# A change to a kernel

A Trainium2 kernel in raw Bass. Each change is traced through the code before it is run; then its result is given, and at the end why.

## The inputs

From the reference program:

~~~python
kernel_name = 'mk_recurrent_d2_jaxref_r8_7bb7ac'
~~~

The reference program's inputs, by name, type and shape:

~~~text
L0_attn_x: float32 [2, 1024, 128]
L0_attn_Wqkv: float32 [128, 384]
L0_attn_bqkv: float32 [384]
L0_attn_Wproj: float32 [128, 128]
L0_attn_bproj: float32 [128]
L0_ffn_norm_gamma: float32 [128]
L0_ffn_slot_norm_gamma: float32 [128]
L0_ffn_slot_embeds: float32 [8, 64, 128]
L0_ffn_w1: float32 [8, 128, 512]
L0_ffn_b1: float32 [8, 512]
L0_ffn_w2: float32 [8, 512, 128]
L0_ffn_b2: float32 [8, 128]
L1_attn_w_qkv: float32 [384, 128]
L1_attn_b_qkv: float32 [384]
L1_attn_w_out: float32 [128, 128]
L1_attn_b_out: float32 [128]
L1_ffn_wg: float32 [128, 16]
L1_ffn_bg: float32 [16]
L1_ffn_w1: float32 [16, 128, 32]
L1_ffn_b1: float32 [16, 32]
L1_ffn_w2: float32 [16, 32, 128]
L1_ffn_b2: float32 [16, 128]
L1_ffn_gamma: float32 [128]
L1_ffn_beta: float32 [128]
~~~

## The kernel

This version passes the check below. Parts that the changes do not touch are left out, as marked.

~~~python
from contextlib import ExitStack
import concourse.bass as bass
import numpy as np
# ... lines 4 to 9 stand in the diff
AX = mybir.AxisListType
P = 128
B, T, E = 2, 1024, 128
NT = B * T // P
TB = T // P
H, D = 16, 8
HG = 4
# ... lines 17 to 31 stand in the diff
LN_EPS = 1e-5
NE0, SL0, HID0 = 8, 64, 512
# ... lines 34 to 43 left out
UNITS, STEP = [], []
for half in range(2):
    first = 4 * half
# ... lines 47 to 50 left out
    STEP.append((len(UNITS), 4, half, [first], (0,)))
    UNITS += [[(first, h, q, 512, 0)] for h in range(HG)]
# ... lines 53 to 59 stand in the diff
HALF_END = [max(n for n in range(NS) if STEP[n][2] == half) for half in range(2)]
PATTERN = [[(i, 0, 512)] for i in (4, 5, 6, 7)] + [
# ... lines 62 to 64 left out
NM = 2 * len(PATTERN)
def place(step, head, j):
    first, count = STEP[step][0], STEP[step][1]
    for u in range(first, first + count):
        for piece in UNITS[u]:
            if piece[0] == j and piece[1] == head:
                return u, piece
# ... lines 72 to 78 stand in the diff
    "xT": (0.46, "A", (("ACT", 0.6),)), "v": (0.9, "A", (("ACT", 0.6),)), "qk": (0.88, "D", (("DVE", 2.25),)),
    "xrT": (0.46, "A", (("ACT", 0.6),)), "embT": (0.46, "A", (("ACT", 0.6),)),
# ... lines 81 to 87 left out
    "stat": (0, "", (("DVE", 2.8),)), "embstat": (0, "", (("DVE", 9.5),)),
    "emb": (0, "", (("POOL", 6.0),)),
# ... lines 90 to 100 stand in the diff
def cost(what):
    kind, arg = what[0], what[1:]
# ... lines 103 to 116 left out
def needs(what):
    kind, arg = what[0], what[1:]
    L, c = (arg + (0, 0))[:2]
# ... lines 120 to 124 left out
    if kind == "norm":
        return [("root", L, c)]
# ... lines 127 to 142 stand in the diff
        return [("norm", 0, L, 3)]
    if kind == "xrT":
# ... lines 145 to 204 left out
        return [("z", L, 3)]
    if kind == "lnroot":
# ... lines 207 to 235 stand in the diff
    if kind == "out":
        return [("pvout", n, u)] + ([("heads",) + divmod(n // GB - 1, 2)] if n >= GB else [])
# ... lines 238 to 249 left out
def streams():
    made = []
    for L in range(2):
# ... lines 253 to 259 stand in the diff
    made.append([("lt", u) for u in range(B * NB0)])
    made.append([("diag", u) for u in range(B * NB0)])
    made.append([w for u in range(B * NB0) for w in (("disp", u, 0), ("disp", u, 1), ("slot", u, 0), ("slot", u, 1))])
# ... lines 263 to 272 left out
        w for k in range(ROUNDS) for w in (("count", k), ("total", k))] + [("limit",), ("offs",)])
    made.append([("hid1", c, f) for c in range(4) for f in range(FC1)])
# ... lines 275 to 281 stand in the diff
    made.append([("mask", n, s) for n in groups for s in range(NS) if STEP[s][4]])
    made.append([("pv", n, s) for n in groups for s in range(NS)])
# ... lines 284 to 290 left out
def schedule():
    rows = streams()
    price, tail, users, follows = {}, {}, {}, {}
    for row in rows:
        for k, what in enumerate(row):
            price[what] = cost(what)
            follows[what] = row[k + 1] if k + 1 < len(row) else None
            for w in needs(what):
                users.setdefault(w, []).append(what)
# ... lines 300 to 305 stand in the diff
        if follows[what]:
            ends.append(max([pe] + [us for _, us in takers]) + tail[follows[what]])
        return max(ends, default=0.0)
    stack = list(price)
    while stack:
        what = stack[-1]
        left = [w for w in users.get(what, []) + [follows[what]] * bool(follows[what]) if w not in tail]
        if left:
            stack += left
# ... lines 315 to 321 stand in the diff
    waiting = [row[::-1] for row in rows]
    tiling, burst = None, None
    while any(waiting):
        ready = []
        for row in waiting:
            if not row or any(w not in done for w in needs(row[-1])):
                continue
            what = row[-1]
            kind = what[0]
# ... lines 331 to 342 stand in the diff
            placed = max(idle, key=lambda r: tail[r[1]])
# ... lines 344 to 350 stand in the diff
        kind = what[0]
        pe, ring, takers = price[what]
# ... lines 353 to 363 left out
        done[what] = end
        if kind in GELU:
# ... lines 366 to 368 left out
CELL, UNIT, NTH = {}, {}, {}
for what in ORDER:
    if cost(what)[1] == "A":
        CELL[what] = len(CELL)
    elif cost(what)[1] == "D":
        UNIT[what] = len(UNIT)
    NTH[what] = 1 + sum(w[0] == what[0] for w in NTH)
def summed(n, step):
    return n * NS + step + 1
def refine(eng, own, src, guess, work):
    for _ in range(3):
        own.link(eng.tensor_tensor(work, guess, guess, ALU.mult))
        own.link(eng.tensor_tensor(work, work, src, ALU.mult))
        own.link(eng.tensor_scalar(work, work, -0.5, 1.5, ALU.mult, ALU.add))
        own.link(eng.tensor_tensor(guess, guess, work, ALU.mult))
def normalise(eng, src, dst, mv, scale, tiles):
    for t in tiles:
        last = eng.tensor_scalar(dst[:, t, :], src[:, t, :], mv[:, t, 0:1], scale[:, t:t + 1], ALU.subtract, ALU.mult)
    return last
class Chain:
    def __init__(self, eng, sem):
        self.eng, self.sem, self.n = eng, sem, 0
    def link(self, ins):
        self.n += 1
        ins.then_inc(self.sem, 1)
        self.eng.wait_ge(self.sem, self.n)
def wait(eng, sem, value):
    if not isinstance(value, int) or value > 0:
        eng.wait_ge(sem, value)
def block_kernel(nc, a, out):
    ctx = ExitStack()
    with ctx:
        def sb(name, shape, dt=F32):
# ... lines 402 to 409 stand in the diff
        rot = sb("rot", [P, 2, T])
        gate = sb("gate", [P, NT, E])
        ident = sb("ident", [P, P])
        identb = sb("identb", [P, P], BF16)
        maskq = sb("maskq", [P, P], BF16)
        stat = sb("stat", [P, 7, 16])
        root = sb("root", [P, 2, 3, NT])
        eroot = sb("eroot", [P, 3, NB0])
        mv = sb("mv", [P, NT, 2])
# ... lines 419 to 422 left out
        wv = sb("wv", [P, E])
        wp = sb("wp", [P, E])
# ... lines 425 to 438 stand in the diff
        attT = sb("attT", [P, 2, BANK])
        outT = sb("outT", [P, 2, BANK])
# ... lines 441 to 448 stand in the diff
        pick = sb("pick", [P, 4])
# ... lines 450 to 456 stand in the diff
        slotsT = F[:, 6144:7168].rearrange("p (b c) -> p b c", b=B)
        semb = F[:, 7168:7680].rearrange("p (k d) -> p k d", k=NB0)
        semT = F[:, 7680:8192]
# ... lines 460 to 473 left out
        before = F[:, 4480:4608]
# ... lines 475 to 486 left out
        ps = ctx.enter_context(nc.psum_tensor("ps", [P, 8, BANK], F32))
        def bank(n):
            return ps[:, n, :]
# ... lines 490 to 493 left out
        s_xin = [sem(f"x_in{c}") for c in range(4)]
        s_ident, s_masks, s_rot = sem("identity_in"), sem("masks_in"), sem("rotation_in")
        s_wA, s_wB, s_bv = sem("projection_weights"), sem("output_weights"), sem("value_bias")
        s_emb_in, s_f0 = sem("slots_in"), sem("soft_weights")
        s_we = [sem(f"expert_weights{s}") for s in range(4)]
        s_f1 = sem("routed_weights")
        s_pad, s_ones = sem("value_padding"), sem("key_ones")
        s_units_full = sem("units_full")
        s_units_read = [sem(f"units_read{s}") for s in range(2)]
# ... lines 503 to 514 stand in the diff
        s_logit, s_es, s_route, s_count = sem("logits"), sem("logit_exps"), sem("route"), sem("count")
        s_limit, s_taken, s_lnstat, s_ln = sem("limit"), sem("taken"), sem("z_moments"), sem("z_scaled")
        s_dve, s_pool = sem("vector_own"), sem("pool_own")
        s_out = sem("out_stored")
        block = ctx.enter_context(nc.Block())
        @block.sync
        def _(sp):
# ... lines 522 to 527 left out
            sp.dma_start(semb, a["slot_emb"]).then_inc(s_emb_in, 16)
            sp.dma_start(gam0[:, :, :], a["gam0"]).then_inc(s_f0, 16)
            sp.dma_start(b1c[:, :, :], a["b1_0"]).then_inc(s_f0, 16)
            sp.dma_start(b2b, a["b2_0"]).then_inc(s_f0, 16)
            for what in ORDER:
                kind, arg = what[0], what[1:]
                if kind == "store":
                    L, c = arg
                    b, half = divmod(c, 2)
# ... lines 537 to 575 stand in the diff
                        sp.wait_ge(s_cells_full, CELL["slot", B * NB0 - 1, 1] + 1)
                    else:
                        sp.wait_ge(s_units_full, UNIT["eo", (e - 4) // 2] + 1)
                    sp.dma_start(w1s[:, e % 4, :], a["w1_0"][:, e, :]).then_inc(s_we[e % 4], 16)
                    sp.dma_start(w2s[:, e % 4], a["w2_0"][:, e]).then_inc(s_we[e % 4], 16)
                elif kind == "ldwA":
                    last = UNIT["qk", 0, 3, 1]
                    sp.wait_ge(s_units_read[last % 2], last // 2 + 1)
# ... lines 584 to 590 left out
                elif kind == "ldf1":
                    sp.wait_ge(s_cells_read, CELL["mix", NT - 1] + 1)
                    for dst, name in ((wg, "wg"), (bgb, "bgb"), (rw1, "rw1"), (rw2, "rw2"), (rb1, "rb1"), (rb2, "rb2"),
                                      (gam1, "gam1"), (bet1, "bet1"), (blocksum, "blocksum"), (before, "before"),
                                      (rank, "rank"), (steps, "steps"), (spread, "spread")):
                        sp.dma_start(dst, a[name]).then_inc(s_f1, 16)
                elif kind == "res":
                    c, = arg
                    b, half = divmod(c, 2)
                    sp.wait_ge(s_added, NTH["add", 1, c])
                    sp.dma_start(out[b, half * BANK:half * BANK + BANK, :].rearrange("(i p) e -> p i e", p=P),
                                 x[:, 4 * c:4 * c + 4, :]).then_inc(s_out, 16)
            sp.wait_ge(s_out, 64)
        @block.gpsimd
# ... lines 605 to 638 stand in the diff
                    refine(pool, own, *(eroot[:, n, :] for n in range(3)))
                    for k in range(NB0):
                        last = pool.tensor_scalar(semb[:, k, :], semb[:, k, :], eroot[:, 1, k:k + 1], None, ALU.mult)
                    own.link(last)
                    pool.tensor_tensor(semb, semb, gam0[:, 1:2, :].to_broadcast([P, NB0, E]), ALU.mult).then_inc(s_emb, 1)
                elif kind == "xr":
# ... lines 645 to 647 left out
                    pool.wait_ge(s_norm, NTH["norm", 0, c, 3])
                    for t in range(4 * c, 4 * c + 4):
                        last = pool.tensor_scalar(xr[:, t, :], xn[:, t, :], root[:, 1, 1, t:t + 1], None, ALU.mult)
# ... lines 651 to 663 stand in the diff
                    slot = first % RING
                    pool.wait_ge(s_cells_read, CELL["exp", n, first + number - 1] + 1)
# ... lines 666 to 668 left out
                                                  channel_multiplier=-1)
                    last.then_inc(s_masked, 1)
# ... lines 671 to 680 stand in the diff
                    if L or b:
                        pool.wait_ge(s_cells_full, CELL[("attT",) + divmod(4 * L + 2 * b - 1, 4)] + 1)
                    pool.tensor_tensor(att[:, :, :, :], raw[:, :, :, :, 0:D].rearrange("p i g h c -> p (i g h) c"),
                                       rden[:, :, :, :].rearrange("p i g h -> p (i g h)").unsqueeze(2).to_broadcast(
                                           [P, TB * GB * HG, D]), ALU.mult).then_inc(s_heads, 1)
# ... lines 686 to 709 left out
        def _(act):
            for dst, name, done in ((ident, "ident", s_ident), (wqk, "wqk0", s_wA), (wv, "wv0", s_wA), (bqk, "bqk0", s_wA),
                                    (identb, "identb", s_masks), (maskq, "maskq", s_masks),
                                    (wp, "wp0", s_wB), (bpb, "bpb0", s_wB), (bv, "bv", s_bv)):
                act.dma_start(dst[:], a[name]).then_inc(done, 16)
            for what in ORDER:
                kind, arg = what[0], what[1:]
                at = 4 + CELL.get(what, 0) % 3
                pair = 2 * (UNIT.get(what, 0) % 2)
                if kind in ("xT", "xrT"):
                    c = arg[-1]
                    act.wait_ge(s_cells_full, CELL[what] + 1)
                    act.activation(xnT[:, BANK * c:BANK * c + BANK], bank(at), ACT.Copy).then_inc(s_cells_read, 1)
# ... lines 723 to 745 stand in the diff
                    act.activation(dispT[:, u % 2, :], two_banks(pair).rearrange("p n c -> p (n c)"), ACT.Exp,
                                   bias=stat[:, 2, u:u + 1], accum_out=stat[:, 3, u:u + 1]
                                   ).then_inc(s_units_read[pair // 2], 1)
                elif kind == "disp":
                    u, half = arg
                    act.wait_ge(s_cells_full, CELL[what] + 1)
                    act.activation(disp[:, u % 2, 4 * half:4 * half + 4, :].rearrange("p i c -> p (i c)"), bank(at), ACT.Copy
                                   ).then_inc(s_cells_read, 1)
                elif kind == "slot":
                    b, k = divmod(arg[0], NB0)
                    first = P * k + SL0 * arg[1]
# ... lines 757 to 800 left out
                elif kind == "hid1":
# ... lines 802 to 805 left out
                    act.activation(rhid[:, FC1 * (c % 2) + f, :], bank(at), ACT.Gelu, bias=rb1[:, f:f + 1]
                                   ).then_inc(s_cells_read, 1)
                elif kind == "exp":
                    n, u = arg
                    act.wait_ge(s_cells_full, CELL[what] + 1)
                    if n * NU + u >= RING:
                        act.wait_ge(s_pv, summed_steps(n * NU + u - RING))
                    act.activation(probs[:, u % RING, :], bank(at), ACT.Exp, scale=SCALE).then_inc(s_cells_read, 1)
                elif kind == "shift":
# ... lines 815 to 821 stand in the diff
                    n, half = arg
                    act.wait_ge(s_pv, summed(n, HALF_END[half]))
                    act.activation(outT[:, half, :], bank(7), ACT.Copy).then_inc(s_outT, 1)
                elif kind == "out":
                    n, half = arg
                    act.wait_ge(s_cells_full, CELL[what] + 1)
                    wait(act, s_heads, n // GB)
# ... lines 829 to 832 left out
        def _(dve):
# ... lines 834 to 844 left out
            def routes(part):
                logit, soft, low, pick1, pick2, tmp = sc
# ... lines 847 to 866 left out
                else:
# ... lines 868 to 872 left out
                    own.link(dve.reciprocal(both, both))
                    own.link(dve.tensor_scalar(both, both, float(B), None, ALU.mult))
# ... lines 875 to 880 stand in the diff
                unit = UNIT.get(what, 0)
                pair = 2 * (unit % 2)
                if kind == "stat":
                    L, c = arg
                    kinds, four = slice(0, 1 if L else 2), slice(4 * c, 4 * c + 4)
                    if L:
                        dve.wait_ge(s_added, NTH["add", 0, c])
# ... lines 888 to 896 left out
                elif kind == "root" and arg[0] == 0:
                    L, c = arg
                    four = slice(4 * c, 4 * c + 4)
                    dve.wait_ge(s_stat, NTH["stat", L, c])
                    refine(dve, own, *(root[:, :, n, four] for n in range(3)))
                elif kind == "norm" and arg[0] == 0:
                    L, c, k = arg
                    normalise(dve, x, xn, mv, root[:, 0, 1, :], range(4 * c + k, 4 * c + k + 1)).then_inc(s_norm, 1)
                elif kind == "qk":
                    L, c, n = arg
# ... lines 907 to 923 stand in the diff
                    own.link(dve.tensor_tensor(eroot[:, 0, :], emv[:, :, 0], emv[:, :, 0], ALU.mult))
                    own.link(dve.tensor_tensor(eroot[:, 0, :], eroot[:, 0, :], emv[:, :, 1], ALU.add))
                    own.link(dve.tensor_scalar(eroot[:, 0, :], eroot[:, 0, :], 1e-24 / E, None, ALU.max))
                    guess(eroot[:, 1, :], eroot[:, 0, :]).then_inc(s_embstat, 1)
                elif kind == "lt":
                    u, = arg
                    dve.wait_ge(s_units_full, unit + 1)
# ... lines 931 to 1035 left out
                elif kind == "max":
                    heads, pattern = 2 * (arg[1] % 2), arg[1] // 2
# ... lines 1038 to 1041 left out
                    dst = maxes[:, heads:heads + 2]
                    if pattern < 4:
                        src, dst = both, dst[:, :, 4 + pattern, 0]
                    elif pattern < 6:
                        i = 2 + 4 * (pattern - 4)
                        src, dst = both.rearrange("p h (n c) -> p h n c", n=2), dst[:, :, i:i + 2, 1]
                    else:
                        src = both.rearrange("p h (n c) -> p h n c", n=4)
                        dst = dst[:, :, 1:TB:2, 2] if pattern == 6 else dst[:, :, 4 * (pattern - 7):4 * (pattern - 7) + 4, 3]
# ... lines 1051 to 1060 left out
        def _(pe):
            def mm(out_, lhsT, rhs, first=True, last=True):
                return pe.matmul(out_, lhsT, rhs, start=first, stop=last)
            for what in ORDER:
                kind, arg = what[0], what[1:]
                cell, unit = CELL.get(what, 0), UNIT.get(what, 0)
                at, pair = 4 + cell % 3, 2 * (unit % 2)
# ... lines 1068 to 1130 left out
                elif kind == "eo":
                    k, = arg
                    pe.wait_ge(s_cells_read, CELL["hid", 2 * k + 1] + 1)
                    for b in range(B):
                        for c in range(HC0):
                            for e in (2 * k, 2 * k + 1):
                                low = SL0 * (e % 2)
# ... lines 1138 to 1200 left out
                elif kind == "hid1":
# ... lines 1202 to 1207 left out
                    last.then_inc(s_cells_full, 1)
                elif kind == "z":
                    c, k = arg
                    pe.wait_ge(s_cells_read, CELL["hid1", c, FC1 - 1] + 1)
                    b, i = divmod(4 * c + k, TB)
                    for f in range(FC1):
                        mm(quarter(pair, 0), rhid[:, FC1 * (c % 2) + f, P * k:P * k + P], rw2[:, f, :], f == 0, False)
                    q, half = divmod(i, 2)
# ... lines 1216 to 1223 stand in the diff
                            mm(bank(pair + k).rearrange("p (n c) -> p n c", n=4), identb[:, :],
# ... lines 1225 to 1254 stand in the diff
                    if diagonal:
                        pe.wait_ge(s_masked, NTH["mask", n, step])
# ... lines 1257 to 1263 stand in the diff
                    n, half = arg
                    pe.wait_ge(s_outT, 2 * n + half + 1)
                    for i in range(4):
                        last = pe.transpose(quarter(at, i), outT[:, half, P * i:P * i + P], ident[:, :])
                    last.then_inc(s_cells_full, 1)
# ... lines 1269 to 1298 left out
    for L in range(2):
# ... lines 1300 to 1345 left out
~~~

## The check

Each version is built for the chip and then run in the instruction-level simulator with its race detector on. The run must end, and the outputs must be finite and agree with the reference within bounds. A version can fail by a data race, a semaphore race, a deadlock, NaN or inf, wrong values, a read of memory that it has not written, or a refusal by the build. The simulator fills memory that was never written with NaN and refuses most reads of bytes that still belong to an earlier tile.

## Change 1, to the kernel above

~~~diff
--- before.py
+++ after.py
@@ -4,6 +4,7 @@
 from concourse import mybir
 F32 = mybir.dt.float32
 BF16 = mybir.dt.bfloat16
+F32R = mybir.dt.float32r
 I32 = mybir.dt.int32
 ALU = mybir.AluOpType
 ACT = mybir.ActivationFunctionType
@@ -17,15 +18,16 @@
 GB = H // HG
 NG = B * GB
 SCALE = float(D) ** -0.5
-TERMS = 9
-KR = TERMS * D
-KM = KR + 2
-MR = 4 * D
+KR = 4 * D
+KM = KR + 3
+TILE = 64
+HALF_MASK = -(1 << 12)
 VC = D + 1
 VP = 32
-QUERY_COPIES = ((0, 0, 2), (2, 0, 3))
-KEY_COPIES = ((0, 0, 3), (3, 0, 2), (5, 1, 1), (6, 0, 1))
+QUERY_COPIES = (slice(0, 4, 2), slice(1, 4, 2))
+KEY_COPIES = (slice(0, 2), slice(2, 4))
 STORES = 16 * (len(QUERY_COPIES) + len(KEY_COPIES))
+LOADED = 3
 NEG = -1.0e30
 FLOOR = -3.0e38
 BANK = 512
@@ -53,7 +55,7 @@
     STEP.append((len(UNITS), 4, half, [first + 1, first + 3], (0, 384)))
     UNITS += [[(first + 1, h, q + 128, 384, 0), (first + 3, h, q + 384, 128, 384)] for h in range(HG)]
     STEP.append((len(UNITS), 2, half, [first + 2], (0, 256)))
-    UNITS += [[(first + 2, h, q + 256, 256, 0), (first + 2, h + 1, q + 256, 256, 256)] for h in (0, 2)]
+    UNITS += [[(first + 2, h, q + 256, 256, 0), (first + 2, h + 2, q + 256, 256, 256)] for h in range(2)]
 NU = len(UNITS)
 RING = NU // 3
 NS = len(STEP)
@@ -72,7 +74,7 @@
 def summed_steps(unit):
     n, u = divmod(unit, NU)
     return n * NS + next(k for k in range(NS) if u < STEP[k][0] + STEP[k][1]) + 1
-HOP, TILING, COLUMN, COLUMN4, LAND, SLACK = 0.2, 0.1, 0.000425, 0.0017, 4.0, 0.0
+HOP, TILING, COLUMN, COLUMN4, LAND, FIRST = 0.2, 0.1, 0.000425, 0.0017, 4.0, 3.0
 ENGINES = ("PE", "ACT", "DVE", "POOL", "SP")
 GELU = ("hid", "hid1")
 COST = {
@@ -90,11 +92,11 @@
     "diag": (0, "", (("DVE", 0.2), ("POOL", 2.0))), "rs": (0, "", (("DVE", 0.2),)), "heads": (0, "", (("DVE", 1.0), ("POOL", 2.0))),
     "routes": (0, "", (("DVE", 2.3),)), "count": (0, "", (("DVE", 1.7),)), "limit": (0, "", (("DVE", 2.2),)),
     "lnstat": (0, "", (("DVE", 2.8),)), "lnroot": (0, "", (("POOL", 2.4),)), "ln": (0, "", (("POOL", 1.6),)), "top": (0, "", (("DVE", 0.3), ("POOL", 0.5))),
-    "high": (0, "", (("ACT", 0.63),)), "middle": (0, "", (("ACT", 0.63),)), "silu": (0, "", (("ACT", 3.7),)),
+    "high": (0, "", (("DVE", 0.5),)), "silu": (0, "", (("ACT", 3.7),)),
     "es": (0, "", (("ACT", 0.4),)), "pvout": (0, "", (("ACT", 0.6),)),
-    "sum": (0, "", (("POOL", 1.27),)), "left": (0, "", (("POOL", 1.16),)), "low": (0, "", (("POOL", 1.16),)),
-    "xr": (0, "", (("POOL", 3.7),)), "vg": (0, "", (("POOL", 0.46),)), "add": (0, "", (("POOL", 2.6),)),
-    "store": (0, "", (("SP", 4.0),)), "ldmax": (0, "", (("SP", 1.3),)), "ldexp": (0, "", (("SP", 4.0),)),
+    "sum": (0, "", (("POOL", 1.27),)), "low": (0, "", (("POOL", 1.16),)),
+    "xr": (0, "", (("POOL", 3.7),)), "add": (0, "", (("POOL", 2.6),)),
+    "store": (0, "", (("SP", 2.4),)), "ld": (0, "", (("SP", 2.4),)),
     "ldw": (0, "", (("SP", 1.3),)), "ldwA": (0, "", (("SP", 2.0),)), "ldwB": (0, "", (("SP", 2.0),)),
     "ldf1": (0, "", (("SP", 8.0),)), "res": (0, "", (("SP", 0.7),)),
 }
@@ -127,16 +129,17 @@
     if kind == "xT":
         return [("norm", L, c, 3)]
     if kind == "v":
-        return [("xT", L, c)] + ([("vg", 4 * (c // 2) + 3), ("ldwA",)] if L else [])
+        return [("xT", L, c)] + ([("pv", GB * (c // 2) + GB - 1, NS - 1), ("ldwA",)] if L else [])
     if kind == "qk":
-        before = (L, c - 1) if c else (L - 1, 3)
-        return [("v", L, c)] + ([("low",) + before + (arg[2],)] if before[0] >= 0 else [])
+        before = c - 2 if c >= 2 else c + 2
+        made = [("store", L if c >= 2 else L - 1, before)] if L or c >= 2 else []
+        return [("v", L, c)] + made + ([("sum", L, c - 1, arg[2])] if c else [("sum", L - 1, 3, arg[2])] if L else [])
     if kind == "sum":
         return [("qk",) + arg]
     if kind == "high":
-        return [("sum",) + arg] + ([("store", L, c - 2)] if c >= 2 else [("store", 0, c + 2)] if L else [])
-    if kind in ("left", "middle", "low"):
-        return [({"left": "high", "middle": "left", "low": "middle"}[kind],) + arg]
+        return [("sum",) + arg]
+    if kind == "low":
+        return [("high",) + arg]
     if kind == "store":
         return [("low", L, c, 0), ("low", L, c, 1)]
     if kind == "xr":
@@ -207,29 +210,25 @@
         return [("lnstat", L)]
     if kind == "ln":
         return [("lnroot", L)]
-    if kind == "ldmax":
+    if kind == "ld":
         return [("store", n // NG, 2 * (n // GB % 2) + 1), ("store", n // NG, 2 * (n // GB % 2))] + (
-            [("max", n - 2, NM - 1)] if n >= 2 else [])
-    if kind == "ldexp":
-        return [("ldmax", n)] + ([("exp", n - 2, NU - 1)] if n >= 2 else [])
-    if kind == "vg":
-        return [("v", n // NG, 2 * (n // GB % 2) + k) for k in range(2)] + ([("pv", n - 2, NS - 1)] if n >= 2 else [])
+            [("max", n - LOADED, NM - 1), ("exp", n - LOADED, NU - 1)] if n >= LOADED else [])
     if kind == "max":
-        return [("ldmax", n)]
+        return [("ld", n)]
     if kind == "top":
-        return [("max", n, NM - 1)] + ([("shift", n - 1)] if n else [])
+        return [("max", n, NM - 1)] + ([("shift", n - 2)] if n >= 2 else [])
     if kind == "shift":
-        return [("top", n)] + ([("exp", n - 2, NU - 1)] if n >= 2 else []) + ([("exp", n - 1, 0)] if n else [])
+        return [("top", n)] + ([("exp", n - 1, 0)] if n else [])
     if kind == "exp":
         unit = n * NU + u - RING
-        return ([("shift", n), ("ldexp", n)] if u == 0 else []) + (
+        return ([("shift", n)] if u == 0 else []) + (
             [("pv",) + divmod(summed_steps(unit) - 1, NS)] if unit >= 0 else [])
     if kind == "mask":
         return [("exp", n, STEP[u][0] + STEP[u][1] - 1)]
     if kind == "pv":
         start = u in (0, HALF_END[0] + 1)
         return [("mask", n, u) if STEP[u][4] else ("exp", n, STEP[u][0] + STEP[u][1] - 1)] + (
-            [("vg", n)] if u == 0 else []) + (
+            [("v", n // NG, 2 * (n // GB % 2) + k) for k in range(2)] if u == 0 else []) + (
             [("pvout", n, 0) if u else ("pvout", n - 1, 1)] if start and (n or u) else [])
     if kind == "pvout":
         return [("pv", n, HALF_END[u])] + ([("out", n - 1, u)] if n else [])
@@ -253,7 +252,7 @@
         for c in range(4):
             made.append([("stat", L, c), ("root", L, c)] + [("norm", L, c, k) for k in range(4)] + [
                 ("xT", L, c), ("v", L, c), ("qk", L, c, 0), ("qk", L, c, 1)])
-            made += [[(kind, L, c, n) for kind in ("sum", "high", "left", "middle", "low")] for n in range(2)]
+            made += [[(kind, L, c, n) for kind in ("sum", "high", "low")] for n in range(2)]
         made.append([("store", L, c) for c in range(4)])
     made += [[("xr", c), ("xrT", c)] for c in range(4)]
     made.append([("embstat",), ("emb",), ("embT",)])
@@ -275,7 +274,7 @@
     made.append([("z", c, k) for c in range(4) for k in range(4)])
     made += [[("lnstat", c), ("lnroot", c)] + [("ln", c, k) for k in range(4)] for c in range(4)]
     groups = range(2 * NG)
-    made += [[("ldmax", n) for n in groups], [("ldexp", n) for n in groups], [("vg", n) for n in groups]]
+    made += [[("ld", n) for n in groups]]
     made.append([w for n in groups for w in [("max", n, u) for u in range(NM)] + [("top", n)]])
     made.append([("shift", n) for n in groups])
     made.append([("exp", n, u) for n in groups for u in range(NU)])
@@ -300,6 +299,8 @@
     def lasts(what):
         pe, ring, takers = price[what]
         return pe + sum(us + HOP for _, us in takers) + (LAND if takers and takers[0][0] == "SP" or what[0] == "shift" else 0.0)
+    def first(what):
+        return "PE" if price[what][0] else price[what][2][0][0]
     def behind(what):
         pe, ring, takers = price[what]
         ends = [lasts(what) + tail[w] for w in users.get(what, ())]
@@ -315,7 +316,7 @@
         else:
             tail[what] = behind(what)
             stack.pop()
-    order, done = [], {}
+    order, done, last = [], {}, {what: takers[-1][0] if takers else "PE" for what, (_, _, takers) in price.items()}
     clock = dict.fromkeys(ENGINES, 0.0)
     size = {"A": 3, "D": 2}
     rings = {"A": [0.0] * 3, "D": [0.0] * 2}
@@ -331,12 +332,14 @@
             if burst and kind != burst and (kind == "exp" or kind in GELU or kind in ("silu", "es", "lt", "lg")):
                 continue
             pe, ring, takers = price[what]
-            at = max([done[w] + HOP for w in needs(what)], default=0.0)
+            at = max([done[w] + (HOP if pe or takers[0][0] != last[w] else 0.0) for w in needs(what)], default=0.0)
+            if kind == "stat" and not what[1]:
+                at = FIRST + what[2]
             if ring:
                 at = max(at, rings[ring][-size[ring]] + HOP)
             ready.append((at, what, row))
         now = [r for r in ready if r[0] <= clock["PE"]]
-        idle = [r for r in now if not price[r[1]][0] and clock[price[r[1]][2][0][0]] <= clock["PE"] + SLACK]
+        idle = [r for r in now if not price[r[1]][0] and clock[price[r[1]][2][0][0]] <= clock["PE"]]
         turn = max(now, key=lambda r: tail[r[1]], default=None)
         fed = [r for r in now if price[r[1]][0]]
         if idle:
@@ -344,7 +347,7 @@
         elif turn:
             placed = turn if not fed or not price[turn[1]][0] else max(fed, key=lambda r: tail[r[1]])
         else:
-            placed = min(ready, key=lambda r: (r[0], -tail[r[1]]))
+            placed = min(ready, key=lambda r: (max(r[0], clock[first(r[1])]), -tail[r[1]]))
         at, what, row = placed
         row.pop()
         order.append(what)
@@ -402,8 +405,8 @@
             return ctx.enter_context(nc.sbuf_tensor(name, shape, dt))
         def sem(name):
             return ctx.enter_context(nc.semaphore(name))
-        q_dram = [nc.dram_tensor(f"q_thirds{n}", [B, 5, D, H, T], BF16, kind="Internal").ap() for n in range(2)]
-        k_dram = [nc.dram_tensor(f"k_thirds{n}", [B, 7, D, H, T], BF16, kind="Internal").ap() for n in range(2)]
+        q_dram = [nc.dram_tensor(f"q_halves{n}", [B, 4, D, H, T], F32, kind="Internal").ap() for n in range(2)]
+        k_dram = [nc.dram_tensor(f"k_halves{n}", [B, 4, D, H, T], F32, kind="Internal").ap() for n in range(2)]
         x = sb("x", [P, NT, E])
         xn = sb("xn", [P, NT, E])
         xnT = sb("xnT", [P, NT * P])
@@ -425,14 +428,11 @@
         bqk = sb("bqk", [P, 2])
         bv = sb("bv", [P, 2])
         bpb = sb("bpb", [P, E])
-        rope = sb("rope", [P, 2, 2, BANK])
-        third = sb("third", [P, 2, 2, 3, BANK], BF16)
-        qmx = sb("qmx", [P, 2, T], BF16)
-        kmx = sb("kmx", [P, 2, T], BF16)
-        qop = sb("qop", [P, 2, HG, T], BF16)
-        kop = sb("kop", [P, 2, HG, T], BF16)
+        rope = sb("rope", [P, 2, BANK])
+        halves = sb("halves", [P, 2, 2, 2, BANK])
+        qop = sb("qop", [P, LOADED, 2, T])
+        kop = sb("kop", [P, LOADED, 2, T])
         vals = sb("vals", [P, B, TB, H, VC])
-        vgrp = sb("vgrp", [P, 2, TB, HG, VP])
         probs = sb("probs", [P, RING, BANK])
         raw = sb("raw", [P, TB, GB, HG, VC])
         att = sb("att", [P, TB, GB * HG, D])
@@ -441,8 +441,8 @@
         rden = sb("rden", [P, TB, GB, HG])
         maxes = sb("maxes", [P, HG, TB, 4])
         top = sb("top", [P, 2, HG, TB])
-        shift = sb("shift", [P, 2, HG, TB], BF16)
-        shiftT = sb("shiftT", [2 * HG * TB, P], BF16)
+        shift = sb("shift", [P, 2, 2, 2, 2, TB], BF16)
+        shiftT = sb("shiftT", [2 * HG * TB, P])
         gam0 = sb("gam0", [P, 2, E])
         b1c = sb("b1c", [P, NE0, HC0])
         count = sb("count", [P, 3])
@@ -450,7 +450,7 @@
         chosen = sb("chosen", [P, 1], I32)
         tried = sb("tried", [P, 3], I32)
         need = sb("need", [P, 1])
-        F = sb("F", [P, 9984])
+        F = sb("F", [P, 9728])
         xr = F[:, 0:2048].rearrange("p (t e) -> p t e", t=NT)
         dispT = F[:, 2048:4096].rearrange("p (r t) -> p r t", r=2)
         disp = F[:, 4096:6144].rearrange("p (r i c) -> p r i c", r=2, i=TB)
@@ -503,12 +503,11 @@
         s_cells_full, s_cells_read = sem("cells_full"), sem("cells_read")
         s_stat, s_norm, s_xr = sem("row_moments"), sem("normed"), sem("soft_xr")
         s_embstat, s_emb = sem("slot_moments"), sem("soft_emb")
-        s_summed, s_high, s_left, s_middle, s_low = (sem(w) for w in ("summed", "high", "less_high", "middle", "low"))
+        s_summed, s_high, s_low = sem("summed"), sem("high"), sem("low")
         s_stored = [sem(f"stored{r}") for r in range(2)]
-        s_mload = [sem(f"max_operands{r}") for r in range(2)]
-        s_xload = [sem(f"exp_operands{r}") for r in range(2)]
-        s_shift_in = [sem(f"shift_in{r}") for r in range(2)]
-        s_vgrp, s_rowtop, s_top, s_masked, s_pv = sem("group_values"), sem("row_tops"), sem("shift_ready"), sem("diagonal_masked"), sem("values_summed")
+        s_load = [sem(f"operands{r}") for r in range(LOADED)]
+        s_shift_in = [sem(f"shift_in{r}") for r in range(LOADED)]
+        s_clear, s_rowtop, s_top, s_masked, s_pv = sem("sums_cleared"), sem("row_tops"), sem("shift_ready"), sem("diagonal_masked"), sem("values_summed")
         s_outT, s_rden, s_heads, s_added = sem("sums_copied"), sem("denominators"), sem("heads_normalised"), sem("x_added")
         s_colmax, s_colsum, s_diag, s_rowmax, s_rsum = sem("column_max"), sem("column_sum"), sem("column_scaled"), sem("row_max"), sem("row_scale")
         s_silu = sem("gate_ready")
@@ -537,39 +536,30 @@
                     span = slice(half * BANK, half * BANK + BANK)
                     for n, dram, copies in ((0, q_dram[L], QUERY_COPIES), (1, k_dram[L], KEY_COPIES)):
                         sp.wait_ge(s_low, NTH["low", L, c, n])
-                        for a0, first, number in copies:
-                            sp.dma_start(dram[b, a0:a0 + number, :, :, span].rearrange("a d h t -> (d h) a t"),
-                                         third[:, half, n, first:first + number, :]).then_inc(s_stored[half], 16)
-                elif kind == "ldmax":
+                        for places in copies:
+                            sp.dma_start(dram[b, places, :, :, span].rearrange("a d h t -> (d h) a t"),
+                                         halves[:, half, n, :, :]).then_inc(s_stored[half], 16)
+                elif kind == "ld":
                     n, = arg
-                    L, b, heads = n // NG, n // GB % 2, slice(n % GB * HG, n % GB * HG + HG)
+                    r, L, b = n % LOADED, n // NG, n // GB % 2
                     for half in range(2):
                         sp.wait_ge(s_stored[half], STORES * (2 * L + b + 1))
-                    if n >= 2:
-                        sp.wait_ge(s_units_full, UNIT["max", n - 2, NM - 1] + 1)
-                    for dst, dram, a0 in ((qmx, q_dram[L], 0), (kmx, k_dram[L], 3)):
-                        sp.dma_start(dst[:, n % 2, :], dram[b, a0:a0 + 4, :, heads, :].rearrange("a d h t -> h (a d) t")
-                                     ).then_inc(s_mload[n % 2], 16)
-                elif kind == "ldexp":
-                    n, = arg
-                    r, L, b, heads = n % 2, n // NG, n // GB % 2, slice(n % GB * HG, n % GB * HG + HG)
-                    if n >= 2:
-                        sp.wait_ge(s_cells_full, CELL["exp", n - 2, NU - 1] + 1)
+                    if n >= LOADED:
+                        sp.wait_ge(s_units_full, UNIT["max", n - LOADED, NM - 1] + 1)
+                        sp.wait_ge(s_cells_full, CELL["exp", n - LOADED, NU - 1] + 1)
                     else:
-                        sp.wait_ge(s_ones, 2)
-                    q_rows = q_dram[L][b, 2:5, :, heads, :].rearrange("a d h t -> (a d) (h t)")
-                    k_rows = k_dram[L][b, 0:5, :, heads, :].rearrange("a d h t -> (a d) (h t)")
-                    for i in range(3):
-                        rows_i = slice(3 * D * i, 3 * D * i + 3 * D)
-                        sp.dma_start(qop[rows_i, r, :, :].rearrange("p h t -> p (h t)"), q_rows).then_inc(s_xload[r], 16)
-                        sp.dma_start(kop[rows_i, r, :, :].rearrange("p h t -> p (h t)"),
-                                     k_rows[D * i:D * i + 3 * D, :]).then_inc(s_xload[r], 16)
+                        sp.wait_ge(s_ones, 4 * LOADED)
+                    for dst, dram in ((qop, q_dram[L]), (kop, k_dram[L])):
+                        for t in range(2):
+                            heads = slice(n % GB * HG + t, n % GB * HG + HG, 2)
+                            sp.dma_start(dst[TILE * t:TILE * t + KR, r, :, :],
+                                         dram[b, :, :, heads, :].rearrange("a d h t -> (a d) h t")).then_inc(s_load[r], 16)
                 elif kind == "shift":
                     n, = arg
                     sp.wait_ge(s_cells_read, CELL[what] + 1)
-                    for part in range(2):
-                        sp.dma_start(qop[KR + part:KR + part + 1, n % 2, :, :],
-                                     shiftT[HG * TB * part:HG * TB * part + HG * TB, :]).then_inc(s_shift_in[n % 2], 16)
+                    for t in range(2):
+                        sp.dma_start(qop[TILE * t + KR + 1:TILE * t + KM, n % LOADED, :, :],
+                                     shiftT[HG * TB * t:HG * TB * t + HG * TB, :]).then_inc(s_shift_in[n % LOADED], 16)
                 elif kind == "ldw":
                     e, = arg
                     if e < 4:
@@ -605,34 +595,23 @@
         def _(pool):
             own = Chain(pool, s_pool)
             pool.memset(vals[:, :, :, :, :], 1.0).then_inc(s_pad, 1)
-            for r in range(2):
-                pool.memset(vgrp[:, r], 0.0).then_inc(s_pad, 1)
-            pool.wait_ge(s_pad, 3)
+            pool.wait_ge(s_pad, 1)
             for what in ORDER:
                 kind, arg = what[0], what[1:]
                 if kind == "sum":
                     L, c, n = arg
                     unit = UNIT["qk", L, c, n]
                     pool.wait_ge(s_units_read[unit % 2], unit // 2 + 1)
-                    pool.tensor_tensor(rope[:, 0, n, :], rope[:, 0, n, :], rope[:, 1, n, :], ALU.add).then_inc(s_summed, 1)
-                elif kind == "left":
-                    L, c, n = arg
-                    pool.wait_ge(s_summed, NTH["sum", L, c, n])
-                    pool.wait_ge(s_high, NTH["high", L, c, n])
-                    pool.tensor_tensor(rope[:, 0, n, :], rope[:, 0, n, :], third[:, c % 2, n, 0, :],
-                                       ALU.subtract).then_inc(s_left, 1)
+                    whole = halves[:, c % 2, n, 1, :]
+                    pool.tensor_tensor(whole, whole, rope[:, n, :], ALU.add).then_inc(s_summed, 1)
                 elif kind == "low":
                     L, c, n = arg
-                    pool.wait_ge(s_left, NTH["left", L, c, n])
-                    pool.wait_ge(s_middle, NTH["middle", L, c, n])
-                    pool.tensor_tensor(third[:, c % 2, n, 2, :], rope[:, 0, n, :], third[:, c % 2, n, 1, :],
-                                       ALU.subtract).then_inc(s_low, 1)
-                elif kind == "root" and arg[0]:
-                    L, c = arg
-                    pool.wait_ge(s_stat, NTH["stat", L, c])
-                    refine(pool, own, *(root[:, 0, n, 4 * c:4 * c + 4] for n in range(3)))
+                    pool.wait_ge(s_high, NTH["high", L, c, n])
+                    whole = halves[:, c % 2, n, 1, :]
+                    pool.tensor_tensor(whole, whole, halves[:, c % 2, n, 0, :], ALU.subtract).then_inc(s_low, 1)
                 elif kind == "norm" and arg[0]:
                     L, c, k = arg
+                    pool.wait_ge(s_added, NTH["add", 0, c])
                     normalise(pool, x, xn, mv, root[:, 0, 1, :], range(4 * c + k, 4 * c + k + 1)).then_inc(s_norm, 1)
                 elif kind == "emb":
                     pool.wait_ge(s_embstat, 1)
@@ -651,13 +630,6 @@
                     own.link(last)
                     pool.tensor_tensor(xr[:, four, :], xr[:, four, :], gam0[:, 0:1, :].to_broadcast([P, 4, E]),
                                        ALU.mult).then_inc(s_xr, 1)
-                elif kind == "vg":
-                    n, = arg
-                    b, heads = n // GB % 2, slice(n % GB * HG, n % GB * HG + HG)
-                    pool.wait_ge(s_cells_read, CELL["v", n // NG, 2 * b + 1] + 1)
-                    if n >= 2:
-                        pool.wait_ge(s_pv, summed(n - 2, NS - 1))
-                    pool.tensor_copy(vgrp[:, n % 2, :, :, 0:VC], vals[:, b, :, heads, :]).then_inc(s_vgrp, 1)
                 elif kind == "mask":
                     n, step = arg
                     first, number = STEP[step][0], STEP[step][1]
@@ -671,10 +643,13 @@
                 elif kind == "top":
                     n, = arg
                     pool.wait_ge(s_rowtop, n + 1)
-                    if n:
-                        pool.wait_ge(s_cells_full, CELL["shift", n - 1] + 1)
-                    own.link(pool.tensor_copy(shift[:, 0], top[:, n % 2]))
-                    pool.tensor_tensor(shift[:, 1], top[:, n % 2], shift[:, 0], ALU.subtract).then_inc(s_top, 1)
+                    if n >= 2:
+                        pool.wait_ge(s_cells_full, CELL["shift", n - 2] + 1)
+                    for t in range(2):
+                        high, heads = shift[:, n % 2, t, 0], top[:, n % 2, t:HG:2, :]
+                        own.link(pool.tensor_copy(high, heads))
+                        last = pool.tensor_tensor(shift[:, n % 2, t, 1], heads, high, ALU.subtract)
+                    last.then_inc(s_top, 1)
                 elif kind == "heads":
                     L, b = arg
                     pool.wait_ge(s_rden, NTH["heads", L, b])
@@ -723,23 +698,14 @@
                 elif kind == "v":
                     L, c = arg
                     act.wait_ge(s_cells_full, CELL[what] + 1)
-                    act.wait_ge(s_pad, 3)
+                    act.wait_ge(s_pad, 1)
                     if L:
-                        act.wait_ge(s_vgrp, GB * (c // 2) + GB)
+                        act.wait_ge(s_pv, summed(GB * (c // 2) + GB - 1, NS - 1))
                     act.activation(vals[:, c // 2, 4 * (c % 2):4 * (c % 2) + 4, :, 0:D].rearrange("p k h c -> p (k h) c"),
                                    bank(at).rearrange("p (n c) -> p n c", c=D), ACT.Copy).then_inc(s_cells_read, 1)
                 elif kind == "embT":
                     act.wait_ge(s_cells_full, CELL[what] + 1)
                     act.activation(semT, bank(at), ACT.Copy).then_inc(s_cells_read, 1)
-                elif kind == "high":
-                    L, c, n = arg
-                    act.wait_ge(s_summed, NTH["sum", L, c, n])
-                    wait(act, s_stored[c % 2], STORES * (2 * L + c // 2))
-                    act.activation(third[:, c % 2, n, 0, :], rope[:, 0, n, :], ACT.Copy).then_inc(s_high, 1)
-                elif kind == "middle":
-                    L, c, n = arg
-                    act.wait_ge(s_left, NTH["left", L, c, n])
-                    act.activation(third[:, c % 2, n, 1, :], rope[:, 0, n, :], ACT.Copy).then_inc(s_middle, 1)
                 elif kind == "lt":
                     u, = arg
                     act.wait_ge(s_colmax, NTH[what])
@@ -815,7 +781,7 @@
                     n, = arg
                     act.wait_ge(s_cells_full, CELL[what] + 1)
                     if n:
-                        act.wait_ge(s_shift_in[(n - 1) % 2], 32 * ((n - 1) // 2 + 1))
+                        act.wait_ge(s_shift_in[(n - 1) % LOADED], 32 * ((n - 1) // LOADED + 1))
                     act.activation(shiftT[:, :], bank(at)[0:2 * HG * TB, 0:P // 2].bitcast(BF16), ACT.Copy
                                    ).then_inc(s_cells_read, 1)
                 elif kind == "pvout":
@@ -875,6 +841,7 @@
                     for b in range(B):
                         last = dve.tensor_tensor(route[:, :, b, :], masked[:, b], both, ALU.mult)
                     last.then_inc(s_route, 1)
+            dve.memset(bank(7), 0.0).then_inc(s_clear, 1)
             own.link(dve.memset(maxes[:, :, :, :], FLOOR))
             for what in ORDER:
                 kind, arg = what[0], what[1:]
@@ -907,17 +874,25 @@
                     dve.wait_ge(s_units_full, unit + 1)
                     dve.wait_ge(s_rot, 16)
                     if L or c:
-                        dve.wait_ge(s_low, NTH[("low", L, c - 1, n) if c else ("low", 0, 3, n)])
+                        dve.wait_ge(s_summed, NTH[("sum", L, c - 1, n) if c else ("sum", 0, 3, n)])
+                    wait(dve, s_stored[c % 2], STORES * (2 * L + c // 2))
                     half = P // 2
                     span = slice(BANK * (c % 2), BANK * (c % 2) + BANK)
-                    dve.scalar_tensor_tensor(rope[:, 0, n, :], bank(pair), bqk[:, n:n + 1], rot[:, 0, span], ALU.add, ALU.mult)
+                    dve.scalar_tensor_tensor(halves[:, c % 2, n, 1, :], bank(pair), bqk[:, n:n + 1], rot[:, 0, span], ALU.add, ALU.mult)
                     for src, dst in ((slice(half, P), slice(0, half)), (slice(0, half), slice(half, P))):
-                        last = dve.scalar_tensor_tensor(rope[dst, 1, n, :], ps[src, pair, :], bqk[src, n:n + 1],
+                        last = dve.scalar_tensor_tensor(rope[dst, n, :], ps[src, pair, :], bqk[src, n:n + 1],
                                                         rot[src, 1, span], ALU.add, ALU.mult)
                     last.then_inc(s_units_read[pair // 2], 1)
+                elif kind == "high":
+                    L, c, n = arg
+                    dve.wait_ge(s_summed, NTH["sum", L, c, n])
+                    dve.tensor_scalar(halves[:, c % 2, n, 0, :].bitcast(I32), halves[:, c % 2, n, 1, :].bitcast(I32), HALF_MASK, None,
+                                      ALU.bitwise_and).then_inc(s_high, 1)
                 elif kind == "embstat":
-                    for r in range(2):
-                        dve.memset(kop[64:KM, r], 1.0).then_inc(s_ones, 1)
+                    for r in range(LOADED):
+                        for t in range(2):
+                            dve.memset(qop[TILE * t + KR:TILE * t + KM, r, :, :], 0.0).then_inc(s_ones, 1)
+                            dve.memset(kop[TILE * t + KR:TILE * t + KM, r, :, :], 1.0).then_inc(s_ones, 1)
                     dve.wait_ge(s_emb_in, 16)
                     dve.wait_ge(s_f0, 48)
                     moments(semb, ebn, emv, range(NB0))
@@ -1216,8 +1191,8 @@
                     mm(quarter(pair, 0), taken[:, P * half:P * half + P], rb2[:, q, b, :], False, True).then_inc(s_units_full, 1)
                 elif kind == "max":
                     n, u = arg
-                    r, heads, pieces, diagonal = n % 2, (2 * (u % 2), 2 * (u % 2) + 1), PATTERN[u // 2], u // 2 >= 7
-                    pe.wait_ge(s_mload[r], 32 * (n // 2 + 1))
+                    r, pieces, diagonal = n % LOADED, PATTERN[u // 2], u // 2 >= 7
+                    pe.wait_ge(s_load[r], 64 * (n // LOADED + 1))
                     pe.wait_ge(s_masks, 32)
                     if diagonal:
                         for k in range(2):
@@ -1225,30 +1200,34 @@
                                maskq[:, :].unsqueeze(1).to_broadcast([P, 4, P]), True, False)
                     c = 0
                     for i, k0, w in pieces:
-                        for k, h in enumerate(heads):
-                            rows_h = slice(MR * h, MR * h + MR)
-                            last = mm(bank(pair + k)[:, c:c + w], qmx[rows_h, r, P * i:P * i + P],
-                                      kmx[rows_h, r, k0:k0 + w], not diagonal, not diagonal or c + w == BANK)
+                        for t in range(2):
+                            rows_t = slice(TILE * t, TILE * t + KR + 1)
+                            last = mm(bank(pair + t)[:, c:c + w], qop[rows_t, r, u % 2, P * i:P * i + P].bitcast(F32R),
+                                      kop[rows_t, r, u % 2, k0:k0 + w].bitcast(F32R), not diagonal,
+                                      not diagonal or c + w == BANK)
                         c += w
                     last.then_inc(s_units_full, 1)
                 elif kind == "exp":
                     n, u = arg
-                    r = n % 2
+                    r = n % LOADED
                     if u == 0:
-                        pe.wait_ge(s_xload[r], 96 * (n // 2 + 1))
-                        pe.wait_ge(s_shift_in[r], 32 * (n // 2 + 1))
+                        pe.wait_ge(s_load[r], 64 * (n // LOADED + 1))
+                        pe.wait_ge(s_shift_in[r], 32 * (n // LOADED + 1))
                     for j, h, q, w, c in UNITS[u]:
-                        last = mm(bank(at)[:, c:c + w], kop[0:KM, r, h, P * j:P * j + P], qop[0:KM, r, h, q:q + w])
+                        rows_h = slice(TILE * (h % 2), TILE * (h % 2) + KM)
+                        last = mm(bank(at)[:, c:c + w], kop[rows_h, r, h // 2, P * j:P * j + P].bitcast(F32R),
+                                  qop[rows_h, r, h // 2, q:q + w].bitcast(F32R))
                     last.then_inc(s_cells_full, 1)
                 elif kind == "shift":
                     pe.wait_ge(s_top, arg[0] + 1)
                     pe.transpose(bank(at)[0:2 * HG * TB, 0:P // 2].bitcast(BF16),
-                                 shift[:, :, :, :].rearrange("p a h i -> p (a h i)"), identb[:, :]).then_inc(s_cells_full, 1)
+                                 shift[:, arg[0] % 2].rearrange("p t a h i -> p (t a h i)"), identb[:, :]).then_inc(s_cells_full, 1)
                 elif kind == "pv":
                     n, step = arg
                     first, number, half, keys, diagonal = STEP[step]
                     if step == 0:
-                        pe.wait_ge(s_vgrp, n + 1)
+                        pe.wait_ge(s_clear, 1)
+                        pe.wait_ge(s_cells_read, CELL["v", n // NG, 2 * (n // GB % 2) + 1] + 1)
                     if step in (0, HALF_END[0] + 1):
                         wait(pe, s_outT, 2 * n + half)
                     pe.wait_ge(s_cells_read, CELL["exp", n, first + number - 1] + 1)
@@ -1257,7 +1236,7 @@
                     for j in keys:
                         for h in range(HG):
                             u, (_, _, q, w, c) = place(step, h, j)
-                            last = mm(ps[VP * h:VP * h + VP, 7, q % BANK:q % BANK + w], vgrp[:, n % 2, j, h, :],
+                            last = mm(ps[VP * h:VP * h + VC, 7, q % BANK:q % BANK + w], vals[:, n // GB % 2, j, n % GB * HG + h, :],
                                       probs[:, u % RING, c:c + w], j == 0, step == HALF_END[half] and j == keys[-1])
                     last.then_inc(s_pv, 1)
                 elif kind == "out":
~~~

### Trace

1. Hunks in order.
- Constants: F32R added; KR=32, KM=35, TILE=64, HALF_MASK=-4096, two-part copies, STORES=16·4=64, LOADED=3.
- UNITS: the two-head unit now pairs h with h+2.
- Costs, `needs`, `streams`, the scheduler: "left", "middle", "vg", "ldmax", "ldexp" go; "ld" arrives; "high" moves to DVE.
- Buffers: q/k DRAM in F32; `halves` new; `rope`, `qop`, `kop`, `shift` reshaped; `shiftT` in F32; `third`, `qmx`, `kmx`, `vgrp` removed; F shrinks.
- Semaphores: s_load, s_shift_in by LOADED; s_clear new; s_left, s_middle, s_vgrp and others gone.
- SP: store, ld, shift.
- Pool: sum, low, top rewritten; `root` for L=1 removed; L=1 `norm` gets a wait on s_added; vg removed.
- ACT: v waits s_pv; high and middle removed; shift-in counts changed.
- DVE: memset of bank 7, qk, high, memsets in embstat.
- PE: max, exp, shift, pv use the new operands.

2. Stores. `halves[:, c%2, n, 0]` is high and `[…, 1]` is low. Query places 0,2 and 1,3 give hi,hi,lo,lo. Key places 0:2 and 2:4 give hi,lo,hi,lo. Their 32-row dot product holds all four products. Each store makes 4 DMAs, so 64 per chunk. For n=0, SP waits s_stored[half] ≥ 64; for L=1, b=1 it waits 64·4=256, which is the four chunks of that half over both layers. These counts close.

3. Reuse of halves. DVE qk for L=0, c=2 waits s_stored[0] ≥ 64·1; for L=1, c=0 it waits 128. Rope reuse waits on the previous s_summed. Pool sum waits s_units_read, DVE high waits s_summed, Pool low waits s_high, SP waits s_low. Each read-after-write across engines has a wait. The AND is on int32 views, which the Trainium skill calls exact in raw-bit mode (DVE scalar operands page, "Raw-bit mode").

4. Loads. Four DMAs of 16 give 64 per n, and PE waits 64·(n//3+1): n=0 → 64, n=3 → 128, n=7 → 192. Slot reuse waits for max and exp of n-3. The initial s_ones count is 3·2·2=12=4·LOADED. The rows memset are 32..34 and 96..98, both within a quadrant and starting on a 32 boundary.

5. Could SP's wait on s_ones now deadlock, since max(0) depends on it as well? `needs("ld")` does not name embstat. It deadlocks only if DVE meets max(0,0) before embstat. Embstat heads its own stream, and DVE has idle time while the store and load land, so it is most likely placed well before. The exact order cannot be formed from the printed lines; the risk is small.

6. Shift. `shift[:, n%2]` flattens as (t a h i), 64 columns. Its transpose gives 64 rows. Rows 32t..32t+31 go to partitions KR+1 and KR+2 of tile t: 32·128=4096 elements against 2·2·1024=4096. Heads `t:HG:2` match head = t+2h. shiftT is fp32, and so is qop. Two DMAs give 32; PE waits 32·(n//3+1), and ACT waits 32·((n-1)//3+1) for the previous group's. Reuse of slot n%2 waits for the transpose of n-2. Row KR is 0 in qop and 1 in kop, harmless in both max and exp.

7. Row tiles and banks. In max, t=0 writes bank(pair) and t=1 writes bank(pair+1), so the two row tiles do not share a bank. In exp the unit pairs h and h+2, which have the same parity and the same row tile. The change to UNITS serves this.

8. PV. The output covers partitions 32h..32h+8 and the stationary is 9 columns of vals. ACT copies all of bank 7, and the untouched partitions come from the DVE memset, ordered by s_clear before PE step 0. PE waits the v cells_read. Overwriting vals in layer 1 waits s_pv for the last group of that batch, in both ACT and `needs`. This closes.

9. The removed Pool branch. The former lines were
`elif kind == "root" and arg[0]:` / `pool.wait_ge(s_stat, NTH["stat", L, c])` / `refine(pool, own, *(root[:, 0, n, 4 * c:4 * c + 4] …))`.
Does another engine take root for L=1? The DVE line is still `elif kind == "root" and arg[0] == 0:`, untouched by the diff. ACT and SP get no new branch. So ("root", 1, c) remains in ORDER through `("stat", L, c), ("root", L, c)`, but no printed engine acts on it.

10. What waits went with it? L=1 norm on Pool now has only `pool.wait_ge(s_added, NTH["add", 0, c])`. It then reads `mv[:, t, 0:1]` and `root[:, 0, 1, :]`. The DVE stat for L=1 starts with `dve.wait_ge(s_added, NTH["add", 0, c])`, then computes the moments and the first guess for the same chunk, signalled through s_stat. Thus s_added releases both the DVE writer and the Pool reader at once. Take c=0: x is added, s_added reaches its value, DVE starts moments on tiles 0..3, and Pool may start `normalise` on tile 0 straight away. The stat is priced at 2.8 us, so Pool would read old layer 0 mv and root while DVE rewrites them.

11. Could an earlier Pool wait cover it by chance? Pool would need to have been ordered, by whatever waits, behind a DVE event later than stat(1,c). The first Pool users of layer 1 DVE work are sum(1,c,·), which follow norm(1,c) through xT, v and qk, so for c=0 none of these comes before. Position in ORDER gives no cross-engine order; per the Trainium skill's architecture overview, engines are independent and synchronise only through semaphores. The omitted Pool lines 645–647 stand in xr, which is layer 0 work, and other work on Pool, part of it left out too, would cover it only by accident for some chunk, not for all four.

12. Correctness beside the race: `refine` does three Newton steps on the guess. Without them layer 1 rows are scaled by a rough inverse root, so the values would also be off. This shows only at the final comparison, after the race detector.

13. Weighing. The missing s_stat edge between the DVE stat writes of mv/root and the Pool norm reads for L=1 exists on any schedule and is met during simulation. The unrefined root is second, and the s_ones ordering a remote third. The forecast is a data race on mv and root.

Verdict before the run: it fails with a data race (chance of passing: 6 in 100).

### Result

The version failed with a data race.

~~~text
RaceCondition: Single-core race (core 0)
READ(mv) without proper synchronization with prior op WRITE(mv) which is DVE instruction #352, but this READ is only synchronized with DVE instructions through #346.
Prior Instruction I-4082 : DVE BNStatsAggregate wait:S[vector_own]>=88 out=[dt.float32@mv_set+8:[[32, 128], [1, 2]]] in=[dt.float32@bnst_set+24:[[96, 128], [1, 6]]] 
Current Instruction I-595 :  PL TensorScalarPtr wait:S[x_added]>=2 out=[dt.float32@xn_set+512:[[2048, 128], [1, 128]]] in=[dt.float32@x_set+512:[[2048, 128], [1, 128]], dt.float32@mv_set+8:[[32, 128], [1, 1]], dt.float32@root_set+20:[[96, 128], [1, 1]]] op0=AluOpType.subtract reverse0=False op1=AluOpType.mult reverse1=False apply_transpose=False is_tensor_scalar_addr=False is_scalar_tensor_tensor=False is_tensor_tensor_scan=False negate_second_output=False  update:S[normed]++1
~~~

## Trying a fix

Steps 9 to 12 found this fault. `mv_set+8`, `root_set+20` and `xn_set+512` place the Pool read at tile 4; it is synchronized only with DVE instructions through #346, while BNStatsAggregate is #352. Restoring Pool's root branch supplies both the `s_stat` wait and the missing refinement.

~~~diff
--- before.py
+++ after.py
@@ -610,4 +610,8 @@
                     whole = halves[:, c % 2, n, 1, :]
                     pool.tensor_tensor(whole, whole, halves[:, c % 2, n, 0, :], ALU.subtract).then_inc(s_low, 1)
+                elif kind == "root" and arg[0]:
+                    L, c = arg
+                    pool.wait_ge(s_stat, NTH["stat", L, c])
+                    refine(pool, own, *(root[:, 0, n, 4 * c:4 * c + 4] for n in range(3)))
                 elif kind == "norm" and arg[0]:
                     L, c, k = arg
~~~

`needs` puts the layer 1 root before its norm, so Pool first waits for the DVE moments and guess, then each refinement link waits for its predecessor. The added wait on `s_added` stays and is already met by then. The run reached layer 1 moments, so an early deadlock over `s_ones` is unlikely. What remains is a later race in layer 1 or the final comparison with the float32r operands, a modest risk. Chance of passing: 88 in 100.

The patched version passed the check.

The run confirms that the restored branch, whose `s_stat` wait puts the read behind the moments, ends the race and that no later fault shows in simulation; the patched version was not run on a chip. That DVE raises `s_stat` after the moments and the guess rests on left-out lines (888–896), and the clean run agrees with it. The message gives DVE #346 as the limit of all the order that the read has, and does not say that this order comes through `x_added`. The patch cures the fault and keeps the rest of the change. It makes the `s_added` wait in `norm` redundant, since `s_stat` already implies it. DVE could refine the layer 1 root instead, with a signal to Pool afterwards.

## Why change 1 failed

Two engines synchronise only through semaphores, as the Trainium skill's architecture overview has it; here Pool's read of `mv` has to be ordered behind one that DVE raises after its write. Before the change, Pool's own `root` step stood ahead of `norm` and waited on `s_stat`, so the later reads of `mv` and `root` were covered too. A chip would be harmed: Pool can read old or half-new values, and the unrefined root would remain on any timing (its numerical effect was not run).

The trace in hindsight. The forecast was right. Steps 9 and 10 decided it and hold: an orphaned `root` for layer 1, and `s_added` releasing DVE writer and Pool reader together.

Step 10 worked the case for c=0; the reported pair is in chunk 1, and whether another Pool wait covered chunk 0 is not shown. Step 11 rested partly on left-out lines (645–647), and its claim that accidental cover would not reach all four chunks was a guess. Step 5 was also a guess about ORDER.

The patched version has the same `s_ones` wait and ran to the end, which settles that doubt for this schedule. It also agrees with the load, shift and bank 7 checks of steps 4, 6 and 8. The second fault of step 12 is gone, since `refine` is back; no run showed its effect alone.

To carry over. When a change deletes an engine's branch for a kind of work that the schedule still lists, check which engine now does that work, and whether the next reader is still ordered behind the writes that the branch waited for, by that semaphore or by another. A wait that also releases the producer, as `s_added` does here, gives no order behind it.
